# A change to a kernel

A Trainium2 kernel in Tile for eight cores. Each change is traced through the code before it is run; then its result is given, and at the end why.

## The inputs

From the reference program:

~~~python
kernel_name = 'mk_adj_resnorm_d1_adj_128_269211'
_drawn_inputs = setup_float32
def setup_float32(seed: int = 0):
    np.random.seed(seed)
    _w = jnp.asarray
    def _rec_inputs():
        import jax
        import jax.numpy as jnp
        _gk = jax.random.key(0)
        x = -9.806e-05 + 1 * jax.random.normal(jax.random.fold_in(_gk, 1), (8192, 128), jnp.float32)
        _a = jax.random.bernoulli(jax.random.fold_in(_gk, 2), 0.00390625, (8192, 8192))
        _a = jnp.logical_or(_a, jnp.eye(8192, dtype=bool))
        _af = _a.astype(jnp.float32)
        _af = _af * jax.random.uniform(jax.random.fold_in(_gk, 3), (8192, 8192), jnp.float32, 0.05, 1)
        adj = _af
        return x, adj
    x, adj = _rec_inputs()
    def _L0_gnn_setup():
        import jax, jax.numpy as jnp
        import numpy as np
        def _lap_mul(A, x):
            d = 1.0 / jnp.sqrt(jnp.sum(A, axis=-1))
            return d[:, None] * (A @ (d[:, None] * x))
        key = jax.random.key(0)
        k1, k2, k3, k4, k5, k6 = jax.random.split(key, 6)
        N, D_IN, D_OUT = (4096, 128, 128)
        x = jax.random.normal(k1, (N, D_IN), dtype=jnp.float32)
        A = jax.random.uniform(k2, (N, N), dtype=jnp.float32)
        s1 = 1.0 / np.sqrt(D_IN)
        W1 = jax.random.uniform(k3, (D_IN, D_OUT), minval=-s1, maxval=s1, dtype=jnp.float32)
        b1 = jax.random.uniform(k4, (D_OUT,), minval=-s1, maxval=s1, dtype=jnp.float32)
        W2 = jax.random.uniform(k5, (D_IN, D_OUT), minval=-s1, maxval=s1, dtype=jnp.float32)
        b2 = jax.random.uniform(k6, (D_OUT,), minval=-s1, maxval=s1, dtype=jnp.float32)
        return {'x': x, 'A': A, 'W1': W1, 'b1': b1, 'W2': W2, 'b2': b2, 'sigma': 1, 'k': 4}
    _L0_gnn_all = _L0_gnn_setup()
    _L0_gnn_in = {k: v for k, v in _L0_gnn_all.items() if k in ('W1', 'b1', 'W2', 'b2', )}
    del _L0_gnn_all
    return {
        "x": x,
        "adj": adj,
        "L0_gnn_W1": _L0_gnn_in["W1"],
        "L0_gnn_b1": _L0_gnn_in["b1"],
        "L0_gnn_W2": _L0_gnn_in["W2"],
        "L0_gnn_b2": _L0_gnn_in["b2"],
    }
def setup_float32(seed=0):
    import zlib
    import numpy as np
    out = dict(_drawn_inputs(seed))
    spreads = {}
    factors = {}
    for name, (base, spread) in spreads.items():
        noise = np.random.default_rng([zlib.crc32(name.encode()), seed]).standard_normal(out[name].shape)
        drawn = base * np.exp(spread * noise) if base else spread * noise
        out[name] = jnp.asarray(drawn.astype(out[name].dtype))
    for name, factor in factors.items():
        out[name] = (out[name] * factor).astype(out[name].dtype)
    return out
def setup_inputs():
    return {k: jnp.asarray(v).astype(jnp.bfloat16) for k, v in setup_float32(0).items()}
~~~

## The kernel

This version passes the check below.

~~~python
import concourse.bass as bass
import concourse.tile as tile
from concourse import mybir
from concourse.masks import make_identity
F32 = mybir.dt.float32
BF16 = mybir.dt.bfloat16
FP16 = mybir.dt.float16
I32 = mybir.dt.int32
U32 = mybir.dt.uint32
U16 = mybir.dt.uint16
ACTF = mybir.ActivationFunctionType
OP = mybir.AluOpType
AX = mybir.AxisListType
ET = mybir.EngineType
ALL8 = [list(range(8))]
NT = 8
PE_SUM = (1, 3, 5)
KB = 1024
A0, B0, C0, D0 = 0, 16 * KB, 32 * KB, 56 * KB
DSIZE = 14 * KB
def input_shard_spec():
    return {"adj": (("core_a", "core_b", "hbm"), None)}
def _allgather(tc, *groups, between=None):
    with tc.collective(replica_groups=ALL8, shared_outs=[o for g in groups for o, _ in g], sems=len(groups)) as cc:
        incs = []
        for recv, g in zip(cc.sems, groups):
            incs.append(sum(cc.remote_dma_broadcast_einops(o, i, remote_sem=recv, repeat="R p f -> S p R f") for o, i in g))
        if between is not None:
            between()
        for recv, g, inc in zip(cc.sems, groups, incs):
            cc.wait_inc(recv, inc, acquire=[o for o, _ in g])
def kernel(tc, ins, outs):
    nc = tc.nc
    adj, x = ins["adj"], ins["x"]
    out = outs[0]
    adj_v = adj.rearrange("(G c i q) (R g m) -> G c q g i R m", G=4, c=4, i=32, q=2, R=8, g=4, m=256)
    out_v = out.rearrange("(r g c i q) d -> c g i r (q d)", r=8, g=4, c=4, i=32, q=2)
    xt_v = x.rearrange("(r g c i q) d -> g c q i r d", r=8, g=4, c=4, i=32, q=2)
    with (
        tc.sbuf_pool(name="const", bufs=1) as cp,
        tc.sbuf_pool(name="ov", bufs=1) as ov,
        tc.psum_pool(name="ps", bufs=1) as pp,
        tc.tile_pool(name="dram", bufs=1, space=bass.MemoryType.DRAM) as dp,
    ):
        nc.scalar.preload_act_table_set("natural_log_exp_and_others")
        pid = nc.gpsimd.partition_id()
        AT = cp.tile([128, 32, 1024], U32, name="AT")
        ATb = AT[:].bitcast(BF16).rearrange("p b (i two) -> p b i two", two=2)
        xown = cp.tile([128, NT, 128], BF16, name="xown")
        xo = x[bass.ds(pid * 1024, 1024), :].rearrange("(g c i q) d -> g i c (q d)", g=4, c=4, i=32, q=2)
        ident = cp.tile([128, 128], BF16, name="ident")
        make_identity(nc, ident[:])
        ones_bf = cp.tile([128, 1], BF16, name="ones_bf")
        nc.vector.memset(ones_bf[:], 1.0)
        ones_f = cp.tile([128, 128], F32, name="ones_f")
        nc.vector.memset(ones_f[:], 1.0)
        neghalf = cp.tile([128, 128], F32, name="neghalf")
        nc.vector.memset(neghalf[:], -0.5)
        zero_bf = cp.tile([128, 512], BF16, name="zero_bf")
        nc.vector.memset(zero_bf[:], 0.0)
        ones_row = cp.tile([128, 128], BF16, name="ones_row")
        nc.vector.memset(ones_row[:], 1.0)
        lnb = cp.tile([128, 1], F32, name="lnb")
        nc.vector.memset(lnb[:], 1e-5)
        io128i = cp.tile([128, 128], I32, name="io128i")
        nc.gpsimd.iota(io128i[:], pattern=[[1, 128]], base=0, channel_multiplier=0)
        io128 = cp.tile([128, 128], BF16, name="io128")
        nc.gpsimd.tensor_copy(io128[:], io128i[:])
        pi = cp.tile([128, 1], I32, name="pi")
        nc.gpsimd.iota(pi[:], pattern=[[0, 1]], base=0, channel_multiplier=1)
        pm = cp.tile([128, 1], I32, name="pm")
        nc.vector.tensor_scalar(pm[:], pi[:], 31, None, op0=OP.bitwise_and)
        pf = cp.tile([128, 1], F32, name="pf")
        nc.vector.tensor_copy(pf[:], pm[:])
        na1 = cp.tile([128, 1], F32, name="na1")
        na2 = cp.tile([128, 1], F32, name="na2")
        nc.vector.tensor_scalar(na1[:], pf[:], 1.0, -1.0, op0=OP.is_ge, op1=OP.mult)
        nc.vector.tensor_scalar(na2[:], pf[:], 2.0, -1.0, op0=OP.is_ge, op1=OP.mult)
        qb = cp.tile([128, 4, 8], I32, name="qb")
        for q in range(4):
            nc.gpsimd.iota(qb[:, q, :], pattern=[[0, 8]], base=(q % 2) * 4096 + 512 * (q // 2), channel_multiplier=0)
        for g in range(4):
            nc.gpsimd.dma_start(out=xown[32 * g:32 * g + 32].rearrange("p (c q) d -> p c (q d)", q=2), in_=xo[g])
        W1 = cp.tile([128, 128], BF16, name="W1")
        W2 = cp.tile([128, 128], BF16, name="W2")
        b1c = cp.tile([128, 1], BF16, name="b1c")
        b1f = cp.tile([128, 1], F32, name="b1f")
        b2r = cp.tile([128, 128], BF16, name="b2r")
        nc.gpsimd.dma_start(out=W1[:], in_=ins["L0_gnn_W1"][:, :])
        nc.gpsimd.dma_start(out=W2[:], in_=ins["L0_gnn_W2"][:, :])
        nc.gpsimd.dma_start(out=b1c[:], in_=ins["L0_gnn_b1"].rearrange("(p o) -> p o", o=1))
        nc.gpsimd.dma_start(out=b2r[:], in_=ins["L0_gnn_b2"].rearrange("(o d) -> o d", o=1).to_broadcast([128, 128]))
        rsum = cp.tile([128, NT], F32, name="rsum")
        zT = cp.tile([128, 1024], BF16, name="zT")
        nbias = cp.tile([128, NT], F32, name="nbias")
        eps = cp.tile([128, NT], F32, name="eps")
        d2v = cp.tile([128, NT], F32, name="d2v")
        idx = cp.tile([128, NT, 4], U32, name="idx")
        Sall = cp.tile([128, NT, 4], F32, name="Sall")
        acc = [pp.tile([128, 512], F32, name=f"acc{h}") for h in range(2)]
        def wk(name):
            return pp.tile([128, 1024], F32, name=name, tag="wk", bufs=3)
        def zero_acc(a):
            for h in range(2):
                nc.tensor.matmul(a[h][:], ones_row[:], zero_bf[:], start=True, stop=False)
        def inv_sqrt(dst, src, bias=0.0):
            nc.scalar.activation(dst, src, ACTF.Ln, bias=bias)
            nc.scalar.activation(dst, dst, ACTF.Exp, scale=-0.5)
        def a_block(R, s, u, v):
            return ATb[:, R * 4 + s // 2, u:v, s % 2]
        zall = [ov.tile([128, 8, 512], BF16, name=f"zall{h}", offset=A0 + 8 * KB * h) for h in range(2)]
        y1 = [ov.tile([128, 8, 128], BF16, name=f"y1_{t}", offset=B0 + 2 * KB * t) for t in range(NT)]
        sel = ov.tile([128, 32], F32, name="sel", offset=D0 + 6 * KB)
        dbc = [ov.tile([128, 512], F32, name=f"dbc{h}", offset=D0 + 2 * KB * h) for h in range(2)]
        hT = ov.tile([128, 1024], BF16, name="hT", offset=D0 + 4 * KB)
        nc.vector.tensor_scalar(sel[:], io128[:, 0:32], pf[:], None, op0=OP.is_equal)
        def product1(piece, u, v, last=False):
            for r in range(8):
                nc.tensor.matmul(acc[u // 512][:, u % 512:(v - 1) % 512 + 1], y1[piece][:, r, :], a_block(r, piece, u, v), start=False, stop=last and r == 7)
        def prod_cols(piece, n):
            product1(piece, 0, min(n * 128, 512))
            if n > 4:
                product1(piece, 512, n * 128)
        with tc.manual_schedule(engines={ET.PE, ET.Activation, ET.DVE, ET.Pool}):
            zero_acc(acc)
            junk = ov.tile([128, 2048], BF16, name="junk", offset=A0 + 8 * KB)
            junk2 = ov.tile([128, 2048], BF16, name="junk2", offset=A0 + 12 * KB)
            dg = [ov.tile([128, 4, 128], F32, name=f"dg{h}", offset=D0 + 10 * KB + 2 * KB * h) for h in range(2)]
            def dbc_mm(h, a, b):
                dps = wk("dps")
                nc.tensor.matmul(dps[:, a * 128:b * 128], ones_f[:], dg[h][:, a:b, :].rearrange("p a b -> p (a b)"), start=True, stop=True)
                nc.vector.tensor_copy(dbc[h][:, a * 128:b * 128], dps[:, a * 128:b * 128])
            rps = [None] * NT
            def dchain(t):
                dt_ = ov.tile([128, 1], F32, name=f"d_{t}", offset=D0 + 8 * KB + 512 + 32 * t)
                inv_sqrt(dt_[:], rps[t][:, 0:1])
                ysrc = ov.tile([128, 128], BF16, name=f"ysrc{t}", offset=D0 + 9 * KB + 256 * (t % 2))
                nc.scalar.activation(ysrc[:], xown[:, t, :], ACTF.Copy, scale=dt_[:])
                def mk_dg():
                    nc.gpsimd.tensor_scalar(dg[t // 4][:, t % 4, :], ident[:], dt_[:], None, op0=OP.mult)
                    if t == NT - 1:
                        fill_key(2)
                nc.scalar.activation(rsum[:, t:t + 1], rps[t][:, 0:1], ACTF.Copy)
                if t == NT - 1:
                    fill_key(1)
                _allgather(tc, [(y1[t][:], ysrc[:])], between=mk_dg)
            keys = [None] * 3
            def fill_key(k):
                keys[k] = ov.tile([128, 2048], F32, name=f"key{k}", offset=C0 + 8 * KB * k)
                nc.gpsimd.iota(keys[k][:].bitcast(I32), pattern=[[1024, 4], [1, 512]], base=0, channel_multiplier=0)
            for t in range(NT):
                part = ov.tile([128, 4], F32, name=f"part{t}", offset=D0 + 8 * KB + 32 * t)
                for G in range(4):
                    n = t * 4 + G
                    stg = ov.tile([128, 2048], BF16, name=f"stg{n}", offset=C0 + 4 * KB * (n % 6))
                    for g in range(4):
                        nc.sync.dma_start(out=stg[32 * g:32 * g + 32, :].rearrange("p (r m) -> p r m", r=8),
                                          in_=adj_v[G, t // 2, t % 2, g])
                    i0 = t * 128 + G * 32
                    if G == 3:
                        nc.vector.tensor_scalar(junk2[:], stg[:], 1.0, 0.0, op0=OP.mult, op1=OP.add, accum_out=part[:, G:G + 1])
                    nc.vector.transpose(AT[:, :, i0:i0 + 32], stg[:].bitcast(U32).rearrange("p (c i) -> p c i", i=32))
                    if G < 2 or (G == 2 and t not in PE_SUM):
                        nc.scalar.activation(junk[:], stg[:], ACTF.Copy, accum_out=part[:, G:G + 1])
                    if G == 0 and t > 0:
                        dchain(t - 1)
                rps[t] = wk("rp")
                if t in PE_SUM:
                    for b in range(64):
                        nc.tensor.matmul(rps[t][64:96, 0:1], ATb[:, b // 2, t * 128 + 64:t * 128 + 96, b % 2], ones_bf[:],
                                         start=(b == 0), stop=(b == 63))
                for G in range(4):
                    if G != 2 or t not in PE_SUM:
                        nc.tensor.matmul(rps[t][32 * G:32 * G + 32, 0:1], sel[:], part[:, G:G + 1], start=True, stop=True)
                if t == NT - 1:
                    dchain(t)
                for pc in range(t - 1):
                    product1(pc, t * 128, (t + 1) * 128)
                if t == 6:
                    dbc_mm(0, 0, 4)
                if 0 < t < NT - 1:
                    prod_cols(t - 1, t + 1)
            def prod_half(piece, h, r0=0, r1=8):
                for r in range(r0, r1):
                    nc.tensor.matmul(acc[h][:], y1[piece][:, r, :], a_block(r, piece, h * 512, h * 512 + 512),
                                     start=False, stop=piece == NT - 1 and r == 7)
            prod_half(6, 0)
            dbc_mm(1, 0, 4)
            prod_half(7, 0)
            nc.vector.tensor_copy(b1f[:], b1c[:])
            augall = [ov.tile([128, 8, 512], BF16, name=f"augall{h}", offset=B0 + 8 * KB * h) for h in range(2)]
            zp, sp, zsq, zl = [None] * 2, [None] * 2, [None] * 2, [None] * 2
            def z_a(h):
                sl = slice(h * 512, (h + 1) * 512)
                nc.vector.tensor_mul(hT[:, sl], acc[h][:], dbc[h][:])
                zp[h] = wk("zp")
                nc.tensor.matmul(zp[h][:, :512], W1[:], hT[:, sl], start=True, stop=True)
                zl[h] = ov.tile([128, 512], F32, name=f"zl{h}", offset=D0 + 6 * KB + 2 * KB * h)
                nc.scalar.activation(zl[h][:], zp[h][:, :512], ACTF.Identity, bias=b1f[:])
                nc.vector.scalar_tensor_tensor(zT[:, sl], zl[h][:], 0.1, zl[h][:], op0=OP.mult, op1=OP.max)
                zsq[h] = ov.tile([128, 512], F32, name=f"zsq{h}", offset=D0 + 2 * KB * h)
                nc.scalar.activation(zsq[h][:], zT[:, sl], ACTF.Square)
            def z_b(h):
                sl = slice(h * 512, (h + 1) * 512)
                sp[h] = wk("sp")
                nc.tensor.matmul(sp[h][:, :512], neghalf[:], zsq[h][:], start=True, stop=True)
                hi = ov.tile([128, 512], BF16, name=f"hi{h}", offset=D0 + 10 * KB)
                nc.scalar.activation(hi[:], sp[h][:, :512], ACTF.Copy)
                u = ov.tile([128, 512], F32, name=f"u{h}", offset=D0 + 6 * KB + 2 * KB * h)
                nc.vector.scalar_tensor_tensor(u[:], hi[:], na1[:], sp[h][:, :512], op0=OP.mult, op1=OP.add)
                mid = ov.tile([128, 512], BF16, name=f"mid{h}", offset=D0 + 11 * KB)
                nc.vector.tensor_copy(mid[:], u[:])
                aug = ov.tile([128, 512], BF16, name=f"aug{h}", offset=D0 + 12 * KB + KB * h)
                nc.vector.scalar_tensor_tensor(aug[:], mid[:], na2[:], u[:], op0=OP.mult, op1=OP.add)
                _allgather(tc, [(zall[h][:], zT[:, sl])],
                           [(augall[h][32 * g:32 * g + 3], aug[32 * g:32 * g + 3, :]) for g in range(4)])
            def z_c(h):
                bp = wk("bp")
                for k in range(4):
                    nc.tensor.matmul(bp[:, k:k + 1], zsq[h][:, k * 128:(k + 1) * 128], ones_f[:, 0:1], start=True, stop=True)
                nc.vector.tensor_scalar(nbias[:, 4 * h:4 * h + 4], bp[:, 0:4], -(1.0 + 2.0 ** -19), -(2.0 ** -13), op0=OP.mult, op1=OP.add)
                nc.vector.tensor_scalar(eps[:, 4 * h:4 * h + 4], bp[:, 0:4], -(2.0 ** -19), -(2.0 ** -13) + 1e-10, op0=OP.mult, op1=OP.add)
            z_a(0)
            fill_key(0)
            prod_half(6, 1)
            z_b(0)
            prod_half(7, 1)
            z_c(0)
            z_a(1)
            z_b(1)
            z_c(1)
            xtab = dp.tile([8, 8, 128, 128], BF16, name="xtab")
            xtf = xtab[:].rearrange("r s p d -> (r s p) d")
            for c in range(4):
                for q in range(2):
                    for g in range(4):
                        nc.sync.dma_start(out=xtab[:, 2 * c + q, 32 * g:32 * g + 32, :].rearrange("r p d -> p r d"),
                                          in_=xt_v[g, c, q])
            acc2 = [pp.tile([128, 512], F32, name=f"acc{h}") for h in range(2)]
            zero_acc(acc2)
            y2 = [None] * NT
            xg = [[None] * 4 for _ in range(NT)]
            dead = AT[:, 0:32:4, :].bitcast(BF16)
            afb = [None] * NT
            def product2(n, last=False):
                s, k = n // 4, n % 4
                for r in (2 * k, 2 * k + 1):
                    for hh in range(2):
                        nc.tensor.matmul(acc2[hh][:], y2[s][:, r, :],
                                         a_block(r, s, hh * 512, (hh + 1) * 512), start=False, stop=False)
            def small(t, cand):
                o = D0 + 13 * KB
                nc.vector.tensor_tensor(cand[:].bitcast(I32), cand[:].bitcast(I32), qb[:].rearrange("p a b -> p (a b)"), op=OP.bitwise_or)
                top = ov.tile([128, 8], F32, name=f"top{t}", offset=o + 256 + 32 * (t % 2))
                nc.vector.max(out=top[:], in_=cand[:])
                tv = top[:].bitcast(U16).rearrange("p (n two) -> p n two", two=2)
                tk = top[:].bitcast(FP16).rearrange("p (n two) -> p n two", two=2)
                dd = ov.tile([128, 4], F32, name=f"dd{t}", offset=o + 320 + 32 * (t % 2))
                nc.vector.tensor_scalar(dd[:], tk[:, 0:4, 1], -1.0, eps[:, t:t + 1], op0=OP.mult, op1=OP.add)
                nc.vector.tensor_scalar(dd[:], dd[:], 1e-10, 131072.0, op0=OP.max, op1=OP.min)
                nc.vector.tensor_copy(idx[:, t, :], tv[:, 0:4, 0])
                ab = ov.tile([128, 2, 4], I32, name=f"ab{t}", offset=o + 448 + 32 * (t % 2))
                nc.vector.tensor_scalar(ab[:, 0, :], idx[:, t, :].bitcast(I32), 127, None, op0=OP.bitwise_and)
                nc.vector.tensor_scalar(ab[:, 1, :], idx[:, t, :].bitcast(I32), 7, None, op0=OP.logical_shift_right)
                afb[t] = ov.tile([128, 2, 4], F32, name=f"afb{t}", offset=o + 512 + 32 * t)
                nc.gpsimd.tensor_copy(afb[t][:], ab[:])
                return dd
            def chain(t, dd):
                o = D0 + 13 * KB
                nc.scalar.activation(dd[:], dd[:], ACTF.Ln)
                nc.scalar.activation(dd[:], dd[:], ACTF.Exp, scale=0.5)
                ssum = ov.tile([128, 1], F32, name=f"ssum{t}", offset=o + 384 + 32 * (t % 2))
                nc.scalar.activation(Sall[:, t, :], dd[:], ACTF.Exp, scale=-0.5, accum_out=ssum[:])
                nc.scalar.activation(d2v[:, t:t + 1], rsum[:, t:t + 1], ACTF.Ln, bias=ssum[:])
                nc.scalar.activation(d2v[:, t:t + 1], d2v[:, t:t + 1], ACTF.Exp, scale=-0.5)
                ysrc = ov.tile([128, 128], BF16, name=f"ysrc2{t}", offset=D0 + 12 * KB + 256 * (t % 2))
                nc.scalar.activation(ysrc[:], xown[:, t, :], ACTF.Copy, scale=d2v[:, t:t + 1])
                y2[t] = ov.tile([128, 8, 128], BF16, name=f"y2_{t}", offset=D0 + 2 * KB * (t % 2))
                groups = [[(y2[t][:], ysrc[:])]]
                if t == NT - 1:
                    d2b = cp.tile([128, NT], BF16, name="d2b")
                    nc.scalar.activation(d2b[:], d2v[:], ACTF.Copy)
                    groups.insert(0, [(D[:], d2b[:])])
                def gathers(ks=range(4)):
                    for k in ks:
                        xg[t][k] = ov.tile([128, 128], BF16, name=f"xg{t}{k}", offset=D0 + 4 * KB + 256 * (t * 4 + k))
                        nc.gpsimd.indirect_dma_start(out=xg[t][k][:], out_offset=None, in_=xtf,
                                                     in_offset=bass.IndirectOffsetOnAxis(ap=idx[:, t, k:k + 1], axis=0))
                if t < NT - 1:
                    _allgather(tc, *groups, between=gathers)
                else:
                    _allgather(tc, *groups, between=lambda: gathers((0, 1)))
                    gathers((2, 3))
            def onehots(t, eng):
                oa = dead[:, 3, (t % 4) * 512:(t % 4) * 512 + 512].rearrange("p (k a) -> p k a", a=128)
                for k in range(4):
                    eng.tensor_scalar(oa[:, k, :], io128[:], afb[t][:, 0, k:k + 1], None, op0=OP.is_equal)
            def weighted_b(t):
                ob = dead[:, 2, t * 256:t * 256 + 256].rearrange("p (k b) -> p k b", b=64)
                for k in range(4):
                    nc.vector.tensor_scalar(ob[:, k, :], io128[:, 0:64], afb[t][:, 1, k:k + 1], Sall[:, t, k:k + 1],
                                            op0=OP.is_equal, op1=OP.mult)
            def ohaT(t):
                return dead[:, t // 4, (t % 4) * 512:(t % 4) * 512 + 512]
            def onehot_t(t):
                oa = dead[:, 3, (t % 4) * 512:(t % 4) * 512 + 512]
                tp = wk("tp")
                tb = tp[:].bitcast(BF16)
                for k in range(4):
                    nc.tensor.transpose(tb[:, k * 128:(k + 1) * 128], oa[:, k * 128:(k + 1) * 128], ident[:])
                nc.scalar.activation(ohaT(t), tb[:, 0:512], ACTF.Copy)
            D = cp.tile([128, 8, NT], BF16, name="D")
            LAG = 9
            seq = [(0, 0), (0, 1), (1, 0), (1, 1), (0, 2), (0, 3), (1, 2), (1, 3)]
            seq += [(t, q) for t in range(2, NT) for q in range(4)]
            OH_BUILD = {17: 0, 18: 1, 21: 2, 23: 3, 25: 4, 28: 5}
            OH_TURN = {21: 0, 22: 1, 25: 2, 27: 3, 29: 4}
            cands = {}
            due = {}
            for n, (t, q) in enumerate(seq):
                if q == 0:
                    cands[t] = ov.tile([128, 32], F32, name=f"cand{t}", offset=D0 + 13 * KB + 128 * (t % 2))
                h = q // 2
                key = keys[(n + 1) % 3]
                kv = key[:].bitcast(FP16).rearrange("p (n two) -> p n two", two=2)
                lhs = zT[:, t * 128:(t + 1) * 128]
                kps = [wk("kp") for _ in range(2)]
                for s in range(4):
                    R = (q % 2) * 4 + s
                    nc.tensor.matmul(kps[s // 2][:, (s % 2) * 512:(s % 2) * 512 + 512], lhs, zall[h][:, R, :], start=True, stop=False)
                for s in range(4):
                    R = (q % 2) * 4 + s
                    nc.tensor.matmul(kps[s // 2][:, (s % 2) * 512:(s % 2) * 512 + 512], ones_row[32 * s:32 * s + 3, :],
                                     augall[h][32 * s:32 * s + 3, R, :], start=False, stop=True)
                if n >= LAG:
                    product2(n - LAG)
                for m in range(2):
                    nc.scalar.activation(kv[:, m * 1024:(m + 1) * 1024, 1], kps[m][:],
                                         ACTF.Identity, scale=2.0, bias=nbias[:, t:t + 1])
                nc.vector.max(out=cands[t][:, q * 8:(q + 1) * 8], in_=key[:])
                if n in due:
                    chain(*due.pop(n))
                if n in OH_BUILD:
                    onehots(OH_BUILD[n], nc.gpsimd)
                if n in OH_TURN:
                    onehot_t(OH_TURN[n])
                if q == 3:
                    due[n + 2] = (t, small(t, cands[t]))
            for v in list(due.values()):
                chain(*v)
            for t in (NT - 2, NT - 1):
                onehots(t, nc.vector)
            for t in range(NT):
                weighted_b(t)
            for t in range(5, NT):
                onehot_t(t)
            for n in range(32 - LAG, 28):
                product2(n)
            xb = ov.tile([128, NT, 128], BF16, name="xb", offset=B0)
            nc.gpsimd.tensor_add(xb[:], xown[:], b2r[:].unsqueeze(1).to_broadcast([128, NT, 128]))
            w = ov.tile([128, 32], F32, name="w", offset=B0 + 2 * KB)
            for hf in range(2):
                gp = wk("gp")
                for n in range(16):
                    t, k = 4 * hf + n // 4, n % 4
                    nc.tensor.matmul(gp[:, n * 64:(n + 1) * 64], ohaT(t)[:, k * 128:(k + 1) * 128],
                                     D[:].rearrange("p r s -> p (r s)"), start=True, stop=True)
                tmp = ov.tile([128, 16, 64], F32, name=f"tmp{hf}", offset=A0 + 4 * KB * hf)
                nc.vector.tensor_mul(tmp[:].rearrange("p n b -> p (n b)"), gp[:], dead[:, 2, hf * 1024:(hf + 1) * 1024])
                nc.vector.reduce_sum(w[:, 16 * hf:16 * hf + 16], tmp[:], axis=AX.X)
            for n in range(28, 32):
                product2(n)
            h2 = ov.tile([128, 1024], BF16, name="h2", offset=B0 + 3 * KB)
            for t in range(NT):
                for k in range(4):
                    n = 4 * t + k
                    dS = ov.tile([128, 128], BF16, name=f"dS{n}", offset=A0 + 8 * KB + 256 * n)
                    nc.vector.tensor_scalar(dS[:], ident[:], w[:, n:n + 1], None, op0=OP.mult)
                    nc.tensor.matmul(acc2[t // 4][:, t % 4 * 128:t % 4 * 128 + 128], xg[t][k][:], dS[:],
                                     start=False, stop=(k == 3 and t % 4 == 3))
            for g in range(4):
                sl = slice(g * 256, g * 256 + 256)
                nc.scalar.activation(h2[:, sl], acc2[g // 2][:, g % 2 * 256:g % 2 * 256 + 256], ACTF.Copy)
            for g in range(4):
                og = ov.tile([128, 2, 128], BF16, name=f"og{g}", offset=B0 + 5 * KB + 512 * g)
                mv = ov.tile([128, 2, 2], F32, name=f"mv{g}", offset=B0 + 7 * KB + 32 * g)
                rstd = ov.tile([128, 2], F32, name=f"rstd{g}", offset=B0 + 7 * KB + 256 + 32 * g)
                op_ = wk("op")
                rr = [ov.tile([128, 128], F32, name=f"rr{g}{s}", offset=B0 + 8 * KB + 512 * (2 * g + s)) for s in range(2)]
                for s in range(2):
                    t = 2 * g + s
                    nc.tensor.matmul(op_[:, s * 128:s * 128 + 128], h2[:, t * 128:(t + 1) * 128], W2[:], start=True, stop=True)
                    nc.vector.scalar_tensor_tensor(rr[s][:], op_[:, s * 128:s * 128 + 128], d2v[:, t:t + 1], xb[:, t, :], op0=OP.mult, op1=OP.add)
                    st = ov.tile([128, 6], F32, name=f"st{t}", offset=B0 + 7 * KB + 512 + 32 * t)
                    nc.vector.bn_stats(st[:], rr[s][:])
                    nc.vector.bn_aggr(mv[:, s, :], st[:])
                inv_sqrt(rstd[:], mv[:, :, 1], bias=lnb[:])
                for s in range(2):
                    nc.vector.tensor_scalar(og[:, s, :], rr[s][:], mv[:, s, 0:1], rstd[:, s:s + 1], op0=OP.subtract, op1=OP.mult)
                oall = ov.tile([128, 8, 256], BF16, name=f"oall{g}", offset=C0 + 4 * KB * g)
                _allgather(tc, [(oall[:], og[:].rearrange("p a b -> p (a b)"))])
                for gg in range(4):
                    nc.sync.dma_start(out=out_v[g, gg], in_=oall[32 * gg:32 * gg + 32])
~~~

## The check

Each version is built for the chip and then run in the instruction-level simulator with its race detector on. The run must end, and the outputs must be finite and agree with the reference within bounds. A version can fail by a data race, a semaphore race, a deadlock, NaN or inf, wrong values, a read of memory that it has not written, or a refusal by the build. The simulator fills memory that was never written with NaN and refuses most reads of bytes that still belong to an earlier tile. Tile gives a tile its slot at its first write; tiles of one tag take their slots in the order in which the code first writes them, while other ready work may be reordered; a deadlock over slots is found when the kernel is built.

## Change 1, to the kernel above

~~~diff
--- before.py
+++ after.py
@@ -121,7 +121,7 @@
             product1(piece, 0, min(n * 128, 512))
             if n > 4:
                 product1(piece, 512, n * 128)
-        with tc.manual_schedule(engines={ET.PE, ET.Activation, ET.DVE, ET.Pool}):
+        with tc.manual_schedule(engines={ET.PE, ET.Activation, ET.DVE, ET.Pool, ET.SP}):
             zero_acc(acc)
             junk = ov.tile([128, 2048], BF16, name="junk", offset=A0 + 8 * KB)
             junk2 = ov.tile([128, 2048], BF16, name="junk2", offset=A0 + 12 * KB)
@@ -174,7 +174,7 @@
                         nc.tensor.matmul(rps[t][32 * G:32 * G + 32, 0:1], sel[:], part[:, G:G + 1], start=True, stop=True)
                 if t == NT - 1:
                     dchain(t)
-                for pc in range(t - 1):
+                for pc in range(t - 1 if t < NT - 1 else 3):
                     product1(pc, t * 128, (t + 1) * 128)
                 if t == 6:
                     dbc_mm(0, 0, 4)
@@ -198,10 +198,10 @@
                 zl[h] = ov.tile([128, 512], F32, name=f"zl{h}", offset=D0 + 6 * KB + 2 * KB * h)
                 nc.scalar.activation(zl[h][:], zp[h][:, :512], ACTF.Identity, bias=b1f[:])
                 nc.vector.scalar_tensor_tensor(zT[:, sl], zl[h][:], 0.1, zl[h][:], op0=OP.mult, op1=OP.max)
+            def z_b(h):
+                sl = slice(h * 512, (h + 1) * 512)
                 zsq[h] = ov.tile([128, 512], F32, name=f"zsq{h}", offset=D0 + 2 * KB * h)
                 nc.scalar.activation(zsq[h][:], zT[:, sl], ACTF.Square)
-            def z_b(h):
-                sl = slice(h * 512, (h + 1) * 512)
                 sp[h] = wk("sp")
                 nc.tensor.matmul(sp[h][:, :512], neghalf[:], zsq[h][:], start=True, stop=True)
                 hi = ov.tile([128, 512], BF16, name=f"hi{h}", offset=D0 + 10 * KB)
@@ -210,32 +210,41 @@
                 nc.vector.scalar_tensor_tensor(u[:], hi[:], na1[:], sp[h][:, :512], op0=OP.mult, op1=OP.add)
                 mid = ov.tile([128, 512], BF16, name=f"mid{h}", offset=D0 + 11 * KB)
                 nc.vector.tensor_copy(mid[:], u[:])
-                aug = ov.tile([128, 512], BF16, name=f"aug{h}", offset=D0 + 12 * KB + KB * h)
-                nc.vector.scalar_tensor_tensor(aug[:], mid[:], na2[:], u[:], op0=OP.mult, op1=OP.add)
+                aug[h] = ov.tile([128, 512], BF16, name=f"aug{h}", offset=D0 + (12 - 2 * h) * KB)
+                nc.vector.scalar_tensor_tensor(aug[h][:], mid[:], na2[:], u[:], op0=OP.mult, op1=OP.add)
                 _allgather(tc, [(zall[h][:], zT[:, sl])],
-                           [(augall[h][32 * g:32 * g + 3], aug[32 * g:32 * g + 3, :]) for g in range(4)])
+                           [(augall[h][32 * g:32 * g + 3], aug[h][32 * g:32 * g + 3, :]) for g in range(4)])
             def z_c(h):
                 bp = wk("bp")
                 for k in range(4):
-                    nc.tensor.matmul(bp[:, k:k + 1], zsq[h][:, k * 128:(k + 1) * 128], ones_f[:, 0:1], start=True, stop=True)
-                nc.vector.tensor_scalar(nbias[:, 4 * h:4 * h + 4], bp[:, 0:4], -(1.0 + 2.0 ** -19), -(2.0 ** -13), op0=OP.mult, op1=OP.add)
-                nc.vector.tensor_scalar(eps[:, 4 * h:4 * h + 4], bp[:, 0:4], -(2.0 ** -19), -(2.0 ** -13) + 1e-10, op0=OP.mult, op1=OP.add)
+                    nc.tensor.matmul(bp[:, k:k + 1], aug[h][0:3, k * 128:(k + 1) * 128], ones_row[0:3, 0:1], start=True, stop=True)
+                nc.vector.tensor_scalar(nbias[:, 4 * h:4 * h + 4], bp[:, 0:4], 2.0 + 2.0 ** -18, -(2.0 ** -13), op0=OP.mult, op1=OP.add)
+                nc.vector.tensor_scalar(eps[:, 4 * h:4 * h + 4], bp[:, 0:4], 2.0 ** -18, -(2.0 ** -13) + 1e-10, op0=OP.mult, op1=OP.add)
+            aug = [None] * 2
             z_a(0)
             fill_key(0)
-            prod_half(6, 1)
+            for pc in range(3, 6):
+                product1(pc, 7 * 128, 8 * 128)
+            prod_half(6, 1, 0, 4)
             z_b(0)
+            prod_half(6, 1, 4, 8)
             prod_half(7, 1)
+            z_a(1)
             z_c(0)
-            z_a(1)
-            z_b(1)
-            z_c(1)
             xtab = dp.tile([8, 8, 128, 128], BF16, name="xtab")
             xtf = xtab[:].rearrange("r s p d -> (r s p) d")
-            for c in range(4):
-                for q in range(2):
-                    for g in range(4):
-                        nc.sync.dma_start(out=xtab[:, 2 * c + q, 32 * g:32 * g + 32, :].rearrange("r p d -> p r d"),
-                                          in_=xt_v[g, c, q])
+            def build_table(after):
+                first = None
+                for c in range(4):
+                    for q in range(2):
+                        for g in range(4):
+                            d = nc.sync.dma_start(out=xtab[:, 2 * c + q, 32 * g:32 * g + 32, :].rearrange("r p d -> p r d"),
+                                                  in_=xt_v[g, c, q])
+                            if first is None:
+                                first = d
+                                tc.add_manual_dep(d.ins, after.ins.name,
+                                                  mybir.DependencyInfo(mybir.DependencyClass.Sync, mybir.DependencyReason.DATA),
+                                                  reason="exchange of z first")
             acc2 = [pp.tile([128, 512], F32, name=f"acc{h}") for h in range(2)]
             zero_acc(acc2)
             y2 = [None] * NT
@@ -310,12 +319,12 @@
                     nc.tensor.transpose(tb[:, k * 128:(k + 1) * 128], oa[:, k * 128:(k + 1) * 128], ident[:])
                 nc.scalar.activation(ohaT(t), tb[:, 0:512], ACTF.Copy)
             D = cp.tile([128, 8, NT], BF16, name="D")
-            LAG = 9
             seq = [(0, 0), (0, 1), (1, 0), (1, 1), (0, 2), (0, 3), (1, 2), (1, 3)]
             seq += [(t, q) for t in range(2, NT) for q in range(4)]
             OH_BUILD = {17: 0, 18: 1, 21: 2, 23: 3, 25: 4, 28: 5}
             OH_TURN = {21: 0, 22: 1, 25: 2, 27: 3, 29: 4}
             cands = {}
+            unit = 0
             due = {}
             for n, (t, q) in enumerate(seq):
                 if q == 0:
@@ -332,12 +341,20 @@
                     R = (q % 2) * 4 + s
                     nc.tensor.matmul(kps[s // 2][:, (s % 2) * 512:(s % 2) * 512 + 512], ones_row[32 * s:32 * s + 3, :],
                                      augall[h][32 * s:32 * s + 3, R, :], start=False, stop=True)
-                if n >= LAG:
-                    product2(n - LAG)
+                if n >= 12:
+                    m = (n - 10) // 4
+                    for _ in range(1 + (m <= 3 and (n - 10) % 4 == 0)):
+                        product2(unit)
+                        unit += 1
                 for m in range(2):
                     nc.scalar.activation(kv[:, m * 1024:(m + 1) * 1024, 1], kps[m][:],
                                          ACTF.Identity, scale=2.0, bias=nbias[:, t:t + 1])
-                nc.vector.max(out=cands[t][:, q * 8:(q + 1) * 8], in_=key[:])
+                mx = nc.vector.max(out=cands[t][:, q * 8:(q + 1) * 8], in_=key[:])
+                if n == 0:
+                    z_b(1)
+                if n == 2:
+                    z_c(1)
+                    build_table(mx)
                 if n in due:
                     chain(*due.pop(n))
                 if n in OH_BUILD:
@@ -354,7 +371,7 @@
                 weighted_b(t)
             for t in range(5, NT):
                 onehot_t(t)
-            for n in range(32 - LAG, 28):
+            for n in range(unit, 28):
                 product2(n)
             xb = ov.tile([128, NT, 128], BF16, name="xb", offset=B0)
             nc.gpsimd.tensor_add(xb[:], xown[:], b2r[:].unsqueeze(1).to_broadcast([128, NT, 128]))
~~~

### Trace

1. The hunks, in order.
   - `manual_schedule` gains `ET.SP`, so the sync queue keeps code order.
   - At t=7 the loop runs pieces 0..2 only.
   - `zsq[h]` and its Square move from `z_a` to `z_b`.
   - `aug` becomes a list, and aug1 goes to D0+10 KB.
   - `z_c` sums three rows of `aug` instead of `zsq`, with new constants.
   - The order becomes z_a(0), pieces 3..5, half of piece 6, z_b(0), the rest, z_a(1), z_c(0).
   - z_b(1) moves to n=0; z_c(1) and `build_table` move to n=2.
   - `LAG` gives way to `unit`.

2. Coverage of product 1. Columns 896:1024 formerly took pieces 0..5 at t=7, then 6 and 7. Now 0..2 run at t=7. `product1(pc, 7*128, 8*128)` runs 3..5 into `acc[1][:, 384:512]`. `prod_half(6,1,0,4)`, `prod_half(6,1,4,8)` and `prod_half(7,1)` supply the rest. The stop flag is still on piece 7, r=7, the last one. Every term appears once.

3. Does augall0 overwrite a y1 piece still needed? augall0 is B0..B0+8 KB, which is y1_0..y1_3. The last read of y1_3 is the new `product1(3, ...)`, coded before z_b(0). augall1 covers y1_4..y1_7, last read by `prod_half(7,1)`, coded before z_b(1) at n=0. Both exchanges name their outputs in `shared_outs`, as before, and the reads precede them in code. Closed.

4. Bytes in D.
   - zsq1 (D0+2..4 KB) replaces dbc1, last read by `tensor_mul` in z_a(1), before n=0.
   - zl1 and u1 share D0+8..10 KB; zl1 is consumed into zT first.
   - hi1 is D0+10..11 KB and aug1 has the same bytes. hi1's only reader is the instruction that makes u1, which precedes aug1 on VectorE, and aug1 reads mid1, na2 and u1 only.
   - The former aug1 at D0+13 KB would have met cand0, which is live at n=0; the move avoids that.
   - aug0 at D0+12 KB is read by z_c(0) and its sends. ysrc2_0 takes it at n=7.

   All of these are consistent.

5. z_c arithmetic. Row 0 of aug is hi, row 1 is bf16(sp-hi), row 2 is the remainder, and their sum is -S/2. The matmul takes `aug[h][0:3, 128 columns]` and `ones_row[0:3, 0:1]`, both bf16 on partitions 0..2, with output [128,1]. Then (2+2^-18)(-S/2) = -(1+2^-19)S, the old nbias, and 2^-18(-S/2) = -2^-19 S, the old eps term. `aug = [None]*2` is bound before the first call. Values agree.

6. Are nbias, eps and zall ready for use? Trips n=0..3 have t in {0,1} and h=0: zT columns 0..255, zall0, augall0, nbias columns 0 and 1, all from half 0. n=4 is (0,2), the first to read zall1 and augall1, exchanged at n=0. nbias column 4 is first read at t=4, n=16, after z_c(1). Closed.

7. PSUM. `wk` has three slots of two banks, and acc takes two banks: eight in all. zero_acc(acc2) needs acc1 released by z_a(1)'s `tensor_mul`, now coded ahead of it. At n=0, sp1 joins two kp tiles; at n=2, bp1 does. Each kp pair is emptied by ScalarE before the ScalarE work of z_b(1), and bp1 is emptied by VectorE after the max. n=3 then finds its slots. No cycle appears.

8. Table. SP now holds stg loads, then 32 table copies, then output copies. The first table copy is tied to the n=2 max by a Sync edge; whichever way the edge points, neither the max nor the earlier stg loads need the table. The gathers first read `xtf` at n=7, after the writes in code. Closed.

9. Product 2 counts. n=12: unit 0. n=13: 1. n=14: 2 and 3. n=15: 4. n=16: 5. n=17: 6. n=18: 7 and 8. n=21: 11. n=22: 12 and 13. n=31: 22. `unit` ends at 23, so range(23,28) and 28..31 complete the 32. Each y2 is made in time: y2_2 at n=13 for unit 8 at n=18, y2_3 at 17 for unit 12 at 22, y2_5 at 25 for unit 20 at 29.

10. Slot sharing: y2_2 has y2_0's offset, D0. chain(2) is due at 11+2=13, but units 2 and 3, which read y2_0, are coded at n=14. Likewise chain(3) at 17 precedes unit 7 at 18. Formerly units 0..3 ran at n=9..12, so this order is new. Is y2_0 overwritten, or does everything lock? Tile makes a tile's release depend on all accessors, and y2_2 gets its bytes at its first write; that write must wait for units 2 and 3, so the read is not stale.

11. Does that wait form a cycle? Units 2 and 3 need TensorE to pass the n=14 kp matmuls. Those need two wk slots, which ScalarE frees with its n=13 activations, coded before chain(2). They need no key, Pool result or y2_2. So even with Pool, or ScalarE inside chain(2), held, TensorE reaches units 2 and 3 and releases y2_0. Every core does the same, so peers become ready. At 17/18, units 7 and 8 need y2_1 and y2_2, not y2_3; the n=17 onehots behind chain(3) on Pool feed TensorE only at n=21. The engine that runs `wait_inc` is not printed; a wait placed on TensorE would lock.

12. Dead AT blocks. onehots(0) at n=17 overwrites dead index 3, R=3 with s=0,1, last read by unit 5 at n=16. ohaT(0) at n=21 writes index 0, read by unit 4 at n=15. weighted_b comes at the end. All are clear.

13. Weighing: the arithmetic, bytes and counts hold. The riskiest access is y2_2 (and y2_3) taking bytes whose old tile is read later in code. The release over all accessors orders it, and TensorE's n=14 work needs nothing behind it. A pass is forecast, with a lock over that slot as the main remaining risk.

Verdict before the run: it passes the check (chance of passing: 66 in 100).

### Result

The version passed the check.

## Why change 1 passed

A near version deadlocked:

~~~text
concourse.bass_interp.DeadlockException: Deadlock detected!
Tile aug1_1095 (needed by I-1096, InstTensorScalarPtr from kernel.py::214) is waiting for a slot of tag 'offset=70656 bytes=1024 bufs=1 align_bytes=32' of pool 'ov' (bufs=1); live tiles on the bytes of that tag's free slots: cand0_1071.
If tiles on the same bytes must be live at the same time, give one of them other bytes, for example with offset= or a larger ring window.
Core 0, ins I-1100, InstRemoteDMABroadcastHostgenTriggerAnt from kernel.py::27 deadlocked waiting for instruction I-1096, InstTensorScalarPtr from kernel.py::214 to complete in instruction I-1100
[cut]
~~~

From that version to this one:

~~~diff
--- before.py
+++ after.py
@@ -211,5 +211,5 @@
                 mid = ov.tile([128, 512], BF16, name=f"mid{h}", offset=D0 + 11 * KB)
                 nc.vector.tensor_copy(mid[:], u[:])
-                aug[h] = ov.tile([128, 512], BF16, name=f"aug{h}", offset=D0 + 12 * KB + KB * h)
+                aug[h] = ov.tile([128, 512], BF16, name=f"aug{h}", offset=D0 + (12 - 2 * h) * KB)
                 nc.vector.scalar_tensor_tensor(aug[h][:], mid[:], na2[:], u[:], op0=OP.mult, op1=OP.add)
                 _allgather(tc, [(zall[h][:], zT[:, sl])],
~~~

The tight place is aug1's bytes once `z_b(1)` has moved to trip n=0, after `mx = nc.vector.max(...)` has written cand0.

With the near version's `D0 + 12 * KB + KB * h`, aug1 starts at 56+13 = 69 KB = 70656, the offset in the message. That is also cand0's start. cand0 is written at n=0, 1, 4 and 5 and read by `small` at n=5, so it stays live. VectorE keeps code order under `manual_schedule`, so the aug1 write stands before the n=1 max. cand0 also cannot finish without n=4 and n=5, which read zall1 and augall1; the exchange that fills augall1 sends aug1. The message shows that end: I-1100, the broadcast, waits for I-1096, the aug1 write, whose slot cand0 holds.

`D0 + (12 - 2 * h) * KB` leaves aug0 at D0+12 KB and puts aug1 at D0+10 KB, on hi1. hi1's only reader makes u1, earlier on VectorE, and aug1 reads only mid1, na2 and u1. The next tiles there, xg of t=6, come after aug1's sends and `z_c(1)`.

In the starting kernel D0+13 KB was safe because `z_b(1)` preceded the whole trip loop. The deciding rule, that a tile waits for live tiles on its bytes, comes from the message.

On a chip. No chip run of this version is shown, and a pass in the simulator leaves that open.

The trace in hindsight. The forecast was right. Step 4 decided it: "The former aug1 at D0+13 KB would have met cand0, which is live at n=0" is the pair the near message names. Step 13 nevertheless ranked the y2_2 slot as the main risk.

Step 11 left open which engine runs `wait_inc`. By default it executes nothing, and this code passes no blocking option, so that doubt closes. Step 8 left the manual edge's direction open and argued that neither direction locks; the run met no lock there.

Step 10's write-before-last-read order also occurs for y2_7: the final `chain(*v)` precedes unit 23, which reads y2_5. The starting kernel has that case too. The passing version has no second fault that the run shows.

To carry over. When a block is moved into a loop, compare the byte range of each fixed-offset tile it writes with the tiles live at the new place, and ask whether the holder's last use needs data that the moved block produces.
